# A change to a kernel

A Trainium2 kernel in raw Bass. Each change is traced through the code before it is run; then its result is given, and at the end why.

## The inputs

From the reference program:

~~~python
kernel_name = 'mk_sandwich_d1_jaxref_r4_3895c6'
_drawn_inputs = setup_inputs
def setup_inputs(seed: int=0):
    np.random.seed(seed)
    _w = jnp.asarray
    def _L0_attn_setup():
        import jax, jax.numpy as jnp
        import numpy as np
        import math
        B, S, D = (4, 512, 256)
        H = 16
        HD = D // H
        DL = 64
        LAMBDA_DECAY = 0.01
        key = jax.random.key(seed)
        ks = jax.random.split(key, 8)
        sc = lambda fan_in: 1.0 / math.sqrt(fan_in)
        return {'x': jax.random.normal(ks[0], (B, S, D), dtype=jnp.float32), 'W_q': jax.random.normal(ks[1], (D, D), dtype=jnp.float32) * sc(D), 'W_k': jax.random.normal(ks[2], (D, D), dtype=jnp.float32) * sc(D), 'W_v': jax.random.normal(ks[3], (D, D), dtype=jnp.float32) * sc(D), 'W_o': jax.random.normal(ks[4], (D, D), dtype=jnp.float32) * sc(D), 'W_down_kv': jax.random.normal(ks[5], (D, DL), dtype=jnp.float32) * sc(D), 'W_up_k': jax.random.normal(ks[6], (DL, D), dtype=jnp.float32) * sc(DL), 'W_up_v': jax.random.normal(ks[7], (DL, D), dtype=jnp.float32) * sc(DL)}
    _L0_attn_in = _L0_attn_setup()
    def _L0_ffn_setup():
        import jax, jax.numpy as jnp
        import numpy as np
        HIDDEN = 256
        N_ROUTED = 16
        N_SHARED = 2
        TOP_K = 2
        MID_R = HIDDEN // 4
        MID_S = HIDDEN // 2
        key = jax.random.key(seed)
        ks = jax.random.split(key, 8)
        s = 0.02
        return {'x': jax.random.normal(ks[0], (2, 256, HIDDEN), dtype=jnp.float32), 'router_w': jax.random.normal(ks[1], (HIDDEN, N_ROUTED), dtype=jnp.float32) * s, 'wg_r': jax.random.normal(ks[2], (N_ROUTED, HIDDEN, MID_R), dtype=jnp.float32) * s, 'wu_r': jax.random.normal(ks[3], (N_ROUTED, HIDDEN, MID_R), dtype=jnp.float32) * s, 'wd_r': jax.random.normal(ks[4], (N_ROUTED, MID_R, HIDDEN), dtype=jnp.float32) * s, 'wg_s': jax.random.normal(ks[5], (N_SHARED, HIDDEN, MID_S), dtype=jnp.float32) * s, 'wu_s': jax.random.normal(ks[6], (N_SHARED, HIDDEN, MID_S), dtype=jnp.float32) * s, 'wd_s': jax.random.normal(ks[7], (N_SHARED, MID_S, HIDDEN), dtype=jnp.float32) * s}
    _L0_ffn_in = _L0_ffn_setup()
    _d = {'L0_attn_x': _L0_attn_in['x'], 'L0_attn_W_q': _L0_attn_in['W_q'], 'L0_attn_W_k': _L0_attn_in['W_k'], 'L0_attn_W_v': _L0_attn_in['W_v'], 'L0_attn_W_o': _L0_attn_in['W_o'], 'L0_attn_W_down_kv': _L0_attn_in['W_down_kv'], 'L0_attn_W_up_k': _L0_attn_in['W_up_k'], 'L0_attn_W_up_v': _L0_attn_in['W_up_v'], 'L0_ffn_router_w': _L0_ffn_in['router_w'], 'L0_ffn_wg_r': _L0_ffn_in['wg_r'], 'L0_ffn_wu_r': _L0_ffn_in['wu_r'], 'L0_ffn_wd_r': _L0_ffn_in['wd_r'], 'L0_ffn_wg_s': _L0_ffn_in['wg_s'], 'L0_ffn_wu_s': _L0_ffn_in['wu_s'], 'L0_ffn_wd_s': _L0_ffn_in['wd_s']}
    _x0 = _d['L0_attn_x']
    _d['L0_attn_x'] = jax.random.normal(jax.random.fold_in(jax.random.key(seed), 1), (2, 2048, 256), dtype=_x0.dtype)
    del _x0
    return _d
def setup_inputs(seed=0):
    import zlib
    import numpy as np
    out = dict(_drawn_inputs(seed))
    spreads = {}
    factors = {}
    for name, (base, spread) in spreads.items():
        noise = np.random.default_rng([zlib.crc32(name.encode()), seed]).standard_normal(out[name].shape)
        drawn = base * np.exp(spread * noise) if base else spread * noise
        out[name] = jnp.asarray(drawn.astype(out[name].dtype))
    for name, factor in factors.items():
        out[name] = (out[name] * factor).astype(out[name].dtype)
    return out
~~~

## The kernel

This version passes the check below. Parts that the changes do not touch are left out, as marked.

~~~python
import numpy as np
import concourse.bass as bass
from concourse import mybir
from contextlib import ExitStack
F32 = mybir.dt.float32
U32 = mybir.dt.uint32
I32 = mybir.dt.int32
BF16 = mybir.dt.bfloat16
F32R = mybir.dt.float32r
ALU = mybir.AluOpType
ACT = mybir.ActivationFunctionType
AX = mybir.AxisListType
P = 128
B, S, D = 2, 2048, 256
T = B * S
H, HD = 16, 16
# ... lines 17 to 20 left out
KT = S // P
CH = 512
QC = S // CH
CT = CH // P
NB = T // CH
NE, MR = 16, 64
NSH, MS = 2, 128
HT = (NSH * MS + NE * MR) // P
EPT = P // MR
LN_EPS = 1e-5
TOP_EPS = 1e-9
SAFE = 60.0
STACK_ROWS = 6 * HD
STACK_DMAS = 12
TILE_ROWS = 4 * HD
HALVES_DMAS = 16
BF16_ONES = float(np.array([0x3F803F80], np.uint32).view(np.float32)[0])
PRIME = 2
FLAGS = 936
def aligned(at):
    return (at + 31) // 32 * 32
def emit(nc, io):
    ctx = ExitStack()
    with ctx:
        sb = lambda n, s, d=F32: ctx.enter_context(nc.sbuf_tensor(n, s, d))
        given = []
        def sem(n):
            given.append(nc.alloc_semaphore(n))
            return given[-1]
        ident = sb("ident", [P, P])
        small = sb("small", [P, 2096])
        xT = sb("xT", [P, KD, T])
        V_all = sb("V_all", [P, B * H, KT, HD])
        decay = sb("decay", [P, 2, S])
        w_qk = sb("w_qk", [P, 2, KD, D])
        w_unit = sb("w_unit", [P, 2, KD, P])
        stack_at = aligned(nc.sbuf_base)
        stack = sb("stack", [P, 2, 4, S], BF16)
        part = sb("part", [P, 2, 2, 3, CH], BF16)
        work_at = aligned(nc.sbuf_base)
        work = sb("work", [P, 17408])
        K_st = nc.alloc_sbuf_tensor_at("K_st", [P, 2, 2, S], F32R, offset=stack_at)
        Q_st = nc.alloc_sbuf_tensor_at("Q_st", [P, 2, 2, S // 2], F32R, offset=work_at + 4 * 3 * S)
        ps = ctx.enter_context(nc.psum_tensor("ps", [P, 8, CH], F32))
        dram = lambda n, s: nc.dram_tensor(n, s, F32, kind="Internal").ap()
        attn_dram = dram("attn_dram", [T, D])
        halves_dram = nc.dram_tensor("halves_dram", [4, 2, B * H, HD, S], F32, kind="Internal").ap()
        parts_dram = nc.dram_tensor("parts_dram", [4, 3, B * H, HD, S], BF16, kind="Internal").ap()
        common = dict(nc=nc, io=io, sem=sem, ident=ident, xT=xT, V_all=V_all, decay=decay, small=small,
                      w_qk=w_qk, w_unit=w_unit, stack=stack, part=part, work=work, ps=ps,
                      attn_dram=attn_dram, parts_dram=parts_dram, halves_dram=halves_dram, K_st=K_st, Q_st=Q_st)
        prologue(**common)
        layer(**common, attend=attention)
        flags = small[:, FLAGS:FLAGS + B * H // 2 + 1].bitcast(I32)
        beyond = nc.values_load(flags[0:1, 0:1], min_val=0, max_val=1)
        with nc.If(beyond == 1):
            nc.all_engine_barrier()
            nc.clear_and_free_semaphores(given)
            nc.all_engine_barrier()
            common["sem"] = lambda n: nc.alloc_semaphore("s_" + n)
            prologue_shifted(**common)
            layer(**common, attend=attention_shifted)
def carve(t, at, *shape):
    n = int(np.prod(shape))
    v = t[:, at:at + n]
    names = "abcd"[:len(shape)]
    if len(shape) > 1:
        v = v.rearrange(f"p ({' '.join(names)}) -> p {' '.join(names)}", **{k: s for k, s in zip(names[1:], shape[1:])})
    return v
def diagonal_masks(small):
    return carve(small, 1840, P), carve(small, 1968, P)
def chunk_at(c):
    return slice(c * CH, (c + 1) * CH) if isinstance(c, int) else bass.ds(c * CH, CH)
def store_parts(sp, parts_dram, part, rows, cols, which, done):
    for a in range(2):
        dst = parts_dram[2 * which + a].rearrange("i h d s -> i (h d) s")[:, rows, cols]
        sp.dma_start(dst.rearrange("i r s -> r i s"), part[:, which, a]).then_inc(done, 16)
def load_stack(sp, stack, parts_dram, m, par, done):
    for kind in range(4):
        src = parts_dram[kind].rearrange("i h d s -> i (h d) s")[:, bass.ds(m * HD, HD)]
        for pt, row, count in ((0, 0, 3), (1, 3, 2), (2, 5, 1)):
# ... lines 102 to 109 stand in the diff
def load_halves(sp, K_st, Q_st, halves_dram, m, par, done):
    for a in range(2):
        keys = halves_dram[2 + a].rearrange("i h d s -> i (h d) s")[:, bass.ds(m * HD, HD)]
        queries = halves_dram[a].rearrange("i h d s -> i (h d) s")[:, bass.ds(m * HD, HD)]
        for g in range(2):
            for i in range(2):
                at = g * TILE_ROWS + 2 * HD * i
                src = keys[i:i + 1].to_broadcast([2, HD, S])
                sp.dma_start(K_st[at:at + 2 * HD, par, a, :].bitcast(F32), src).then_inc(done, 16)
                src = queries[:, :, g * (S // 2):(g + 1) * (S // 2)]
                sp.dma_start(Q_st[at:at + 2 * HD, par, a, :].bitcast(F32), src).then_inc(done, 16)
def prologue(nc, io, sem, ident, xT, V_all, decay, small, w_qk, w_unit, K_st, Q_st, work, ps, halves_dram, **_):
    w_k = carve(work, 0, KD, D)
    w_v = carve(work, 512, KD, D)
    w_q = carve(work, 1024, KD, D)
    w_kv = carve(work, 1536, KD, D)
    w_kvT = carve(work, 2048, KD, D)
    w_dn = carve(work, 2560, KD, LAT)
    w_uk = carve(work, 2688, D)
    w_uv = carve(work, 2944, D)
    w_cT = carve(work, 3200, D)
    w_veff = carve(work, 3456, KD, D)
    xin = carve(work, 4096, 4, CT, D)
    xn = carve(work, 8192, 2, CT, D)
    bn = carve(small, 0, NB, CT, 6)
    mv = carve(small, 192, NB, CT, 2)
    ve = carve(small, 256, NB, CT)
    rs = carve(small, 288, NB, CT)
    mhalf = carve(small, 320, CT)
    neg_mean = carve(small, 324, NB, CT)
    shift = carve(small, 356, NB, CT)
    bound = carve(small, 928, 2)
    bound_new = carve(small, 930, 2)
    split = carve(work, 12288, 2, CH)
    part = carve(work, 13312, 2, 2, 2, CH)
    ident_in, w_in, dec_in = sem("ident_in"), sem("w_in"), sem("dec_in")
    x_in = [sem(f"x_in{i}") for i in range(4)]
    kv_sum, kvT_ps, kvT_sb = sem("kv_sum"), sem("kvT_ps"), sem("kvT_sb")
    cT_ps, cT_sb, eff_ps, eff_sb = sem("cT_ps"), sem("cT_sb"), sem("eff_ps"), sem("eff_sb")
    stats, aggr, var_eps, rstd, xn_ready = sem("stats"), sem("aggr"), sem("var_eps"), sem("rstd"), sem("xn_ready")
    proj_ps, proj_free, prep_link, prep_sb, w_set, bound_set, shift_c, stack_in = (sem("p_" + n) for n in (
        "proj_ps", "proj_free", "prep_link", "prep_sb", "w_set", "bound_set", "shift_c", "stack_in"))
    parts_out = [sem(f"p_out{i}") for i in range(2)]
    half_set, xT_ps, xT_sb, v_ps, v_sb = sem("half_set"), sem("xT_ps"), sem("xT_sb"), sem("v_ps"), sem("v_sb")
    x_dram = io["L0_attn_x"].rearrange("b s d -> (b s) d").rearrange("(n j p) d -> n p j d", j=CT, p=P)
    rows = lambda w: w.rearrange("(k p) n -> p k n", p=P)
    with nc.Block() as block:
        @block.sync
        def _(sp):
            sp.dma_start(ident[:, :], io["c_ident"]).then_inc(ident_in, 16)
            for dst, name in ((w_k, "L0_attn_W_k"), (w_v, "L0_attn_W_v"), (w_dn, "L0_attn_W_down_kv"), (w_q, "L0_attn_W_q")):
                sp.dma_start(dst, rows(io[name])).then_inc(w_in, 16)
            sp.dma_start(w_uk[0:LAT], io["L0_attn_W_up_k"]).then_inc(w_in, 16)
            sp.dma_start(w_uv[0:LAT], io["L0_attn_W_up_v"]).then_inc(w_in, 16)
            def load_block(n):
                if n >= 4:
                    sp.wait_ge(xn_ready, n - 3)
                sp.dma_start(xin[:, n % 4], x_dram[n]).then_inc(x_in[n % 4], 16)
            for n in range(4):
                load_block(n)
            for r in range(P // STRIP):
                for sign in range(2):
                    sp.dma_start(decay[STRIP * r:STRIP * (r + 1), sign, :], io["c_decay"][sign]).then_inc(dec_in, 16)
            for mask, dst in enumerate(diagonal_masks(small)):
                sp.dma_start(dst, io["c_diag"][mask]).then_inc(dec_in, 16)
            for n in range(4, NB):
                load_block(n)
            for k in range(2 * QC):
                sp.wait_ge(prep_sb, k + 1)
                c, which = divmod(k, 2)
                store_halves(sp, halves_dram, part, slice(0, P), c, which, parts_out[which])
            for which in range(2):
                sp.wait_ge(parts_out[which], 2 * 16 * QC)
            sp.wait_ge(xn_ready, NB)
            load_halves(sp, K_st, Q_st, halves_dram, 0, 0, stack_in)
            sp.wait_ge(w_in, 6 * 16)
            sp.wait_ge(dec_in, 10 * 16)
            sp.wait_ge(stack_in, 16 * HALVES_DMAS)
        @block.gpsimd
        def _(pool):
# ... lines 190 to 200 left out
        def _(dve):
            def prepare(k):
# ... lines 203 to 210 left out
                nc.vector.tensor_tensor(split[:, 0], src, decay[:, which, chunk_at(c)], ALU.mult)
                nc.vector.tensor_tensor(split[:, 1], src, decay[:, 1 - which, chunk_at(c)], ALU.mult)
# ... lines 213 to 246 left out
        def _(pe):
# ... lines 248 to 271 left out
            for n in range(NB):
# ... lines 273 to 286 left out
                if n < QC:
                    for which in range(2):
# ... lines 289 to 293 left out
                        for k in range(KD):
                            m = nc.tensor.matmul(ps[:, i % 4], w_unit[:, which, k], xT[:, k, n * CH:(n + 1) * CH], start=k == 0, stop=k == KD - 1)
                        m.then_inc(proj_ps, 1)
        @block.scalar
        def _(act):
# ... lines 299 to 310 left out
            for n in range(NB):
                if n < NB - 1:
                    normalise(n + 1)
                for k in range(KD):
                    act.wait_ge(xT_ps, 2 * n + k + 1)
                    nc.scalar.copy(xT[:, k, n * CH:(n + 1) * CH], ps[:, 4 + k, :]).then_inc(xT_sb, 1)
# ... lines 317 to 322 left out
def attention(nc, sem, ident, xT, V_all, decay, small, w_qk, w_unit, K_st, Q_st, work, ps, attn_dram, halves_dram, first_block, **_):
    probs = carve(work, 0, 3, S)
    Vg = carve(work, 10240, 2, KT, STRIP)
    O_sb = carve(work, 11264, CH)
    att = carve(work, 11776, KT, 2 * HD)
    split = carve(work, 12288, 2, CH)
    part = carve(work, 13312, 2, 2, 2, CH)
# ... lines 330 to 338 left out
    names = ("vg w proj_ps proj_free prep_link prep_sb sc_ps masked exp_done pv_done o_sb oT_ps rden_sb att_sb").split()
    s_ = {n: sem("a_" + n) for n in names}
    s_.update(att_out=sem("a_att_out"), stk0=sem("a_stk0"), stk1=sem("a_stk1"), out0=sem("a_out0"), out1=sem("a_out1"))
    vg_set, bd_all, bd_link, flag = sem("vg_set"), sem("a_bd_all"), sem("a_bd_link"), sem("a_flag")
    wait = lambda eng, name, v: eng.wait_ge(s_[name], v + PRIME)
    prime = lambda eng, *ns: [eng.sem_inc(s_[n], PRIME) for n in ns]
    NSTEP = KT
    HALF = S // 2
# ... lines 347 to 351 left out
    chunk = lambda c: slice(c * CH, (c + 1) * CH)
    def cut(lo, hi):
        while lo < hi:
            end = min(hi, (lo // CH + 1) * CH)
            yield lo, end
            lo = end
    def score_pieces(kt, half):
        a, z = half * HALF, (half + 1) * HALF
        own = kt * P
        for lo, hi in cut(a, min(z, own)):
            yield lo, hi - lo, RISE
        for lo, hi in cut(max(a, own), z):
            yield lo, hi - lo, FALL
    def half_of(s, half):
        return 2 * ((2 * s + half) % (ACC // 2))
    def halves_done(n, s, half):
        h = 2 * s + half
        return n * NHALF + (h - 1 if h < 2 else h - 2)
# ... lines 370 to 373 left out
    def own_block(s):
        at = s * P % HALF
        bank = half_of(s, s * P // HALF) + at // CH
        return ps[:, bank, at % CH:at % CH + P]
# ... lines 378 to 384 left out
    with nc.Block() as block:
        @block.sync
        def _(sp):
            def store_att(it):
                wait(sp, "att_sb", 2 * it + 2)
                dst = attn_dram.rearrange("(b t p) (u d) -> b u p t d", b=B, p=P, d=2 * HD)
                sp.dma_start(dst[bass.ds(it // (H // 2), 1), bass.ds(it % (H // 2), 1)].rearrange("b u p t d -> p (b u t) d"), att).then_inc(s_["att_out"], 16)
            def pair(it, prep, first, last):
                for par in range(2):
                    n = it * 2 + par
                    end = last and par
                    if par == 1 and prep:
                        for which in range(2):
                            wait(sp, "prep_sb", 2 * it + which + 1)
                            store_halves(sp, halves_dram, part, bass.ds((it // PPU + 1) * P, P), it % PPU, which, s_[f"out{which}"])
                    if not end:
                        wait(sp, "sc_ps", n * NHALF)
# ... lines 402 to 404 left out
                        load_halves(sp, K_st, Q_st, halves_dram, n + 1, 1 - par, s_[f"stk{1 - par}"])
                    if par == 0 and not first:
                        store_att(it - 1)
                    if end:
# ... lines 409 to 412 left out
                        wait(sp, "sc_ps", n * NHALF)
                        first_block["weights"](sp, 0)
            pairs(sp, pair)
            wait(sp, "sc_ps", B * H * NHALF)
# ... lines 417 to 420 left out
        def _(pool):
            first_block["gpsimd_start"](pool)
            prime(pool, "vg", "w", "att_out", "stk0", "stk1", "out0", "out1")
            def values(m, par):
                nc.gpsimd.tensor_copy(Vg[:, par, :, 0:HD], V_all[:, bass.ds(m, 1)].rearrange("p o k d -> p (o k) d")).then_inc(s_["vg"], 1)
            def weights(half):
                nc.gpsimd.tensor_copy(w_unit[:, :, :, :], w_qk[:, :, :, bass.ds(half * P, P)]).then_inc(s_["w"], 1)
# ... lines 428 to 432 left out
            def pair(it, prep, first, last):
                for par in range(2):
# ... lines 435 to 441 left out
                    else:
                        wait(pool, "prep_sb", PREPS)
                        nc.gpsimd.tensor_tensor(after_bd, bound[:, 0:1], bound[:, 1:2], ALU.mult)
                        nc.gpsimd.partition_all_reduce(bound_all, bound, P, bass.bass_isa.ReduceOp.max).then_inc(bd_all, 1)
                        first_block["first_factors"](pool, 0)
                        first_block["second_factors"](pool, 0)
            pairs(pool, pair)
        @block.vector
        def _(dve):
            first_block["vector_start"](dve)
            prime(dve, *"proj_free prep_link prep_sb masked o_sb rden_sb att_sb".split())
            def mask(n, s):
                wait(dve, "sc_ps", n * NHALF + 2 * s + s * P // HALF + 1)
                nc.vector.tensor_tensor(own_block(s), own_block(s), dmask, ALU.mult).then_inc(s_["masked"], 1)
            def prepare(piece, c, which, k, bank):
                at = chunk_at(c)
                pt = part[:, which]
                if piece == 0:
                    wait(dve, "prep_sb", k)
                    wait(dve, "proj_ps", k + 1)
                    wait(dve, f"out{which}", k // 2 * 32)
                    nc.vector.tensor_tensor(split[:, 0], ps[:, bank], decay[:, which, at], ALU.mult)
                    nc.vector.tensor_tensor(split[:, 1], ps[:, bank], decay[:, 1 - which, at], ALU.mult)
                elif piece == 1:
                    nc.vector.tensor_reduce(bound_new[:, which:which + 1], ps[:, bank], AX.X, ALU.max, apply_absolute_value=True).then_inc(s_["proj_free"], 1)
                    wait(dve, "proj_free", k + 1)
                    nc.vector.tensor_tensor(bound[:, which:which + 1], bound[:, which:which + 1], bound_new[:, which:which + 1], ALU.max)
                    nc.vector.tensor_copy(pt[:, :, 0].bitcast(F32R), split).then_inc(s_["prep_link"], 1)
                elif piece == 2:
                    wait(dve, "prep_link", k + 1)
                    nc.vector.tensor_tensor(pt[:, :, 1].bitcast(F32R), split, pt[:, :, 0], ALU.subtract).then_inc(s_["prep_sb"], 1)
            def copy_sums(m, par):
                wait(dve, "pv_done", (m + 1) * NSTEP)
                nc.vector.tensor_copy(O_sb, ps[:, ACC + par]).then_inc(s_["o_sb"], 1)
            def normalise(m, par):
                wait(dve, "oT_ps", m + 1)
                oT = ps[:, ACC + par].rearrange("p (j c d) -> p j c d", j=CT, c=QC)
                nc.vector.reciprocal(rden, oT[:, :, :, HD]).then_inc(s_["rden_sb"], 1)
                wait(dve, "rden_sb", m + 1)
                if par == 0:
                    wait(dve, "att_out", m // 2 * 16)
                dst = att[:, :, par * HD:(par + 1) * HD].rearrange("p (c j) d -> p j c d", c=QC)
                nc.vector.tensor_tensor(dst, oT[:, :, :, 0:HD], rden.unsqueeze(3).to_broadcast([P, CT, QC, HD]),
                                        ALU.mult).then_inc(s_["att_sb"], 1)
            def set_flag():
                dve.wait_ge(bd_all, 1)
                nc.vector.tensor_tensor(bound_new[:, 0:1], bound_all[:, 0:1], bound_all[:, 1:2], ALU.mult).then_inc(bd_link, 1)
                dve.wait_ge(bd_link, 1)
                nc.vector.tensor_scalar(flags[:, 0:1], bound_new[:, 0:1], SAFE, None, ALU.is_gt).then_inc(flag, 1)
            def pair(it, prep, first, last):
                for par in range(2):
                    n = it * 2 + par
                    idle = ACC + 1 - par
                    for s in range(NSTEP):
                        mask(n, s)
                        if s == 2 and not (first and par == 0):
                            copy_sums(n - 1, 1 - par)
                        if s == 5 and not (first and par == 0):
                            normalise(n - 1, 1 - par)
                        if prep and par == 0 and s >= 8 and s < 11:
                            prepare(s - 8, it % PPU, 0, 2 * it, idle)
                        if prep and par == 0 and s >= 12 and s < 15:
                            prepare(s - 12, it % PPU, 1, 2 * it + 1, idle)
                        if last and par:
                            if s == 7:
                                set_flag()
                                first_block["constants"](dve)
                            if s == 11:
                                first_block["first_statistics"](dve, 0)
                            if s == 12:
                                first_block["first_norm"](dve, 0)
                            if s == 13:
                                first_block["second_statistics"](dve, 0)
            pairs(dve, pair)
            copy_sums(B * H - 1, 1)
            normalise(B * H - 1, 1)
            first_block["top_two"](dve, 0)
        @block.tensor
        def _(pe):
            first_block["tensor_start"](pe)
            prime(pe, *"proj_ps sc_ps pv_done oT_ps".split())
            def project(at, which, bank):
                for k in range(KD):
# ... lines 525 to 539 stand in the diff
                    m = nc.tensor.matmul(ps[STRIP * c:STRIP * (c + 1), ACC + par], Vg[:, par, s], probs[:, probs_of(par, s), chunk(c)],
                                         start=s == 0, stop=s == NSTEP - 1, skip_group_check=True)
                m.then_inc(s_["pv_done"], 1)
            def transposes(m, par):
                wait(pe, "o_sb", m + 1)
                for j in range(CT):
                    i = nc.tensor.transpose(ps[:, ACC + par, j * P:(j + 1) * P], O_sb[:, j * P:(j + 1) * P], ident[:, :])
                i.then_inc(s_["oT_ps"], 1)
            def pair(it, prep, first, last):
                for par in range(2):
                    n = it * 2 + par
                    idle = ACC + 1 - par
                    end = last and par
                    wait(pe, "vg", n + 1)
# ... lines 554 to 565 stand in the diff
                            at = ((it // PPU + 1) // KD) * S + (it % PPU) * CH
                            if s == 7:
                                wait(pe, "w", it + 1)
                                if not first:
                                    wait(pe, "att_sb", n)
                                project(at, 0, idle)
                            if s == 11:
                                wait(pe, "proj_free", 2 * it + 1)
                                project(at, 1, idle)
                        if end:
                            if s == 7:
                                wait(pe, "att_sb", n)
                                first_block["constants"](pe)
                            if 7 <= s < 11:
                                first_block["router"](pe, 0, first_block["T1"] + s - 7)
                            if s == 15:
                                for k in range(KD):
                                    first_block["router"](pe, 0, first_block["T2"] + k)
            pairs(pe, pair)
            for s in (NSTEP - 2, NSTEP - 1):
                products(1, B * H - 1, s)
            first_block["router"](pe, 0, first_block["LG"])
            transposes(B * H - 1, 1)
            first_block["router"](pe, 0, first_block["CT_"])
        @block.scalar
        def _(act):
            first_block["scalar_start"](act)
            prime(act, "exp_done")
            def pair(it, prep, first, last):
                for par in range(2):
                    n = it * 2 + par
                    for s in range(NSTEP):
                        for half in range(2):
                            if half == s * P // HALF:
                                wait(act, "masked", n * NSTEP + s + 1)
                            else:
                                wait(act, "sc_ps", n * NHALF + 2 * s + half + 1)
                            if half == 0:
                                wait(act, "pv_done", tiles_done(par, n, s))
                            src = ps[:, half_of(s, half):half_of(s, half) + 2].rearrange("p a b -> p (a b)")
                            nc.scalar.activation(probs[:, probs_of(par, s), half * HALF:(half + 1) * HALF], src, ACT.Exp,
                                                 scale=SCALE).then_inc(s_["exp_done"], 1)
                        if last and par:
                            if s == 7:
                                for which in range(2):
                                    wait(act, f"out{which}", (NPAIR // PPU - 1) * (32 * QC))
                            if 7 <= s < 11:
                                first_block["copy_out"](act, 0, first_block["T1"] + s - 7)
                            if s == 14:
                                first_block["second_norm"](act, 0)
            pairs(act, pair)
            for k in range(KD):
                first_block["copy_out"](act, 0, first_block["T2"] + k)
            first_block["copy_out"](act, 0, first_block["LG"])
            first_block["exps"](act, 0)
            first_block["keep_x1"](act, 0)
            first_block["copy_out"](act, 0, first_block["CT_"])
def prologue_shifted(nc, io, sem, ident, xT, V_all, decay, small, w_qk, w_unit, stack, part, work, ps, parts_dram, **_):
    w_k = carve(work, 0, KD, D)
    w_v = carve(work, 512, KD, D)
    w_q = carve(work, 1024, KD, D)
    w_kv = carve(work, 1536, KD, D)
    w_kvT = carve(work, 2048, KD, D)
    w_dn = carve(work, 2560, KD, LAT)
    w_uk = carve(work, 2688, D)
    w_uv = carve(work, 2944, D)
    w_cT = carve(work, 3200, D)
    w_veff = carve(work, 3456, KD, D)
    xin = carve(work, 4096, 4, CT, D)
    xn = carve(work, 8192, 2, CT, D)
    bn = carve(small, 0, NB, CT, 6)
    mv = carve(small, 192, NB, CT, 2)
    ve = carve(small, 256, NB, CT)
    rs = carve(small, 288, NB, CT)
    mhalf = carve(small, 320, CT)
    neg_mean = carve(small, 324, NB, CT)
    shift = carve(small, 356, NB, CT)
    bound = carve(small, 928, 2)
    bound_new = carve(small, 930, 2)
    split = carve(work, 12288, 2, CH)
# ... lines 646 to 656 left out
    with nc.Block() as block:
        @block.sync
        def _(sp):
# ... lines 660 to 677 left out
            for k in range(2 * QC):
                sp.wait_ge(prep_sb, k + 1)
                c, which = divmod(k, 2)
                store_parts(sp, parts_dram, part, slice(0, P), chunk_at(c), which, parts_out[which])
# ... lines 682 to 708 left out
        def _(dve):
            def prepare(k):
# ... lines 711 to 718 left out
                nc.vector.tensor_tensor(split[:, 0], src, decay[:, which, chunk_at(c)], ALU.mult)
                nc.vector.tensor_tensor(split[:, 1], src, decay[:, 1 - which, chunk_at(c)], ALU.mult)
# ... lines 721 to 758 left out
        def _(pe):
# ... lines 760 to 783 left out
            for n in range(NB):
# ... lines 785 to 798 left out
                if n < QC:
                    for which in range(2):
# ... lines 801 to 805 left out
                        for k in range(KD):
                            m = nc.tensor.matmul(ps[:, i % 4], w_unit[:, which, k], xT[:, k, n * CH:(n + 1) * CH], start=k == 0, stop=k == KD - 1)
                        m.then_inc(proj_ps, 1)
        @block.scalar
        def _(act):
# ... lines 811 to 822 left out
            for n in range(NB):
                if n < NB - 1:
                    normalise(n + 1)
                for k in range(KD):
                    act.wait_ge(xT_ps, 2 * n + k + 1)
                    nc.scalar.copy(xT[:, k, n * CH:(n + 1) * CH], ps[:, 4 + k, :]).then_inc(xT_sb, 1)
# ... lines 829 to 834 left out
def attention_shifted(nc, sem, ident, xT, V_all, decay, small, w_qk, w_unit, stack, part, work, ps, attn_dram, parts_dram, first_block, **_):
    probs = carve(work, 0, 3, S)
    diag_s = carve(work, 6144, 2, S)
    Vg = carve(work, 10240, 2, KT, STRIP)
    O_sb = carve(work, 11264, CH)
    att = carve(work, 11776, KT, 2 * HD)
    split = carve(work, 12288, 2, CH)
# ... lines 842 to 856 left out
    names = ("vg w proj_ps proj_free prep_link prep_sb sc_ps exp_done pv_done o_sb oT_ps rden_sb att_sb d_ps d_sb "
             "mx_ps mx_mul mx_red mx_all mx_neg mxT_ps mx_link mx_part mx_rows z_ps z_add bd bd_link bd_all flag dg dexp").split()
    s_ = {n: sem("a_" + n) for n in names}
    s_.update(att_out=sem("a_att_out"), stk0=sem("a_stk0"), stk1=sem("a_stk1"), out0=sem("a_out0"), out1=sem("a_out1"))
    vg_set, mneg_set = sem("vg_set"), sem("mneg_set")
    wait = lambda eng, name, v: eng.wait_ge(s_[name], v + PRIME)
    prime = lambda eng, *ns: [eng.sem_inc(s_[n], PRIME) for n in ns]
    NSTEP = KT
    HALF = S // 2
# ... lines 866 to 870 left out
    chunk = lambda c: slice(c * CH, (c + 1) * CH)
    def guarded(eng, slot, body, counts):
        eng.wait_ge(mneg_set, 1)
        wait(eng, "flag", slot + 1)
        flag = eng.value_load(flags[0:1, slot:slot + 1] if isinstance(slot, int) else flags[0:1, bass.ds(slot, 1)], min_val=0, max_val=1)
# ... lines 876 to 880 left out
    def cut(lo, hi):
        while lo < hi:
            end = min(hi, (lo // CH + 1) * CH)
            yield lo, end
            lo = end
    def score_pieces(kt, half):
        a, z = half * HALF, (half + 1) * HALF
        for lo, hi in cut(a, min(z, kt * P)):
            yield lo, hi - lo, QU, KU
        for lo, hi in cut(max(a, kt * P + P), z):
            yield lo, hi - lo, QL, KL
    def half_of(s, half):
        return 2 * ((2 * s + half) % (ACC // 2))
    def halves_read(n, s, half):
        h = 2 * s + half
# ... lines 896 to 907 left out
    with nc.Block() as block:
        @block.sync
        def _(sp):
            def store_att(it):
                wait(sp, "att_sb", 2 * it + 2)
                dst = attn_dram.rearrange("(b t p) (u d) -> b u p t d", b=B, p=P, d=2 * HD)
                sp.dma_start(dst[bass.ds(it // (H // 2), 1), bass.ds(it % (H // 2), 1)].rearrange("b u p t d -> p (b u t) d"), att).then_inc(s_["att_out"], 16)
# ... lines 915 to 921 left out
            def pair(it, prep, first, last):
                for par in range(2):
                    n = it * 2 + par
                    end = last and par
                    if not end:
                        wait(sp, "sc_ps", n * NHALF)
# ... lines 928 to 933 left out
                    if end:
# ... lines 935 to 938 left out
                        wait(sp, "sc_ps", n * NHALF)
                        first_block["weights"](sp, 0)
                    if par == 0 and prep:
                        for which in range(2):
                            wait(sp, "prep_sb", 2 * it + which + 1)
                            store_parts(sp, parts_dram, part, bass.ds((it // PPU + 1) * P, P), chunk_at(it % PPU), which, s_[f"out{which}"])
# ... lines 945 to 947 left out
            wait(sp, "sc_ps", B * H * NHALF)
# ... lines 949 to 952 left out
        def _(pool):
            first_block["gpsimd_start"](pool)
            prime(pool, "dg", "bd_all", "vg", "w", "att_out", "stk0", "stk1", "out0", "out1", "mx_rows")
            def values(m, par):
                nc.gpsimd.tensor_copy(Vg[:, par, :, 0:HD], V_all[:, bass.ds(m, 1)].rearrange("p o k d -> p (o k) d")).then_inc(s_["vg"], 1)
            def weights(half):
                nc.gpsimd.tensor_copy(w_unit[:, :, :, :], w_qk[:, :, :, bass.ds(half * P, P)]).then_inc(s_["w"], 1)
            def bounds(slot):
                wait(pool, "bd", slot + 1)
                nc.gpsimd.tensor_tensor(after_bd, bound[:, 0:1], bound[:, 1:2], ALU.mult)
                nc.gpsimd.partition_all_reduce(bound_all, bound, P, bass.bass_isa.ReduceOp.max).then_inc(s_["bd_all"], 1)
# ... lines 964 to 970 left out
            def place_diagonal(n, par, kt):
# ... lines 972 to 974 left out
                at = slice(kt * P, (kt + 1) * P)
# ... lines 976 to 995 left out
        def _(dve):
            first_block["vector_start"](dve)
            prime(dve, *"proj_free prep_link prep_sb o_sb rden_sb att_sb d_sb mx_mul mx_red mx_all mx_neg mx_link mx_part z_add bd bd_link flag".split())
            def prepare(c, which, k, bank):
                at = slice(c * CH, (c + 1) * CH) if isinstance(c, int) else bass.ds(c * CH, CH)
# ... lines 1001 to 1016 left out
            def set_flag(slot):
# ... lines 1018 to 1020 left out
                at = flags[:, slot:slot + 1] if isinstance(slot, int) else flags[:, bass.ds(slot, 1)]
# ... lines 1022 to 1034 left out
            def diagonals(m, par, bank):
                if not isinstance(m, int) or m > 1:
# ... lines 1037 to 1042 left out
            def maxima(m, par, bank):
# ... lines 1044 to 1056 left out
                if not isinstance(m, int) or m:
# ... lines 1058 to 1100 left out
        def _(pe):
            first_block["tensor_start"](pe)
            prime(pe, *"proj_ps sc_ps pv_done oT_ps d_ps mx_ps mxT_ps z_ps".split())
            def project(at, which, bank):
                for k in range(KD):
                    m = nc.tensor.matmul(ps[:, bank], w_unit[:, which, k], xT[:, k, at:at + CH] if isinstance(at, int) else xT[:, k, bass.ds(at, CH)],
                                         start=k == 0, stop=k == KD - 1)
                m.then_inc(s_["proj_ps"], 1)
            def scores(par, n, s, half):
                wait(pe, "exp_done", halves_read(n, s, half))
                for q0, w, q, k in score_pieces(s, half):
                    m = nc.tensor.matmul(ps[:, half_of(s, half) + q0 // CH % 2, q0 % CH:q0 % CH + w],
                                         stack[0:ROWS + 3, par, k, s * P:(s + 1) * P],
                                         stack[0:ROWS + 3, par, q, q0:q0 + w], start=True, stop=True)
                m.then_inc(s_["sc_ps"], 1)
            def products(par, n, s):
                wait(pe, "dg", n * KT + s + 1)
                wait(pe, "exp_done", n * NHALF + 2 * s + 2)
# ... lines 1119 to 1133 left out
            def maxima(m, par, bank):
                for t in range(KT):
                    for kc in range(QC):
                        if t or kc:
                            wait(pe, "mx_red", m * (KT * QC) + t * QC + kc)
                        lo, hi = kc * CH, (kc + 1) * CH
# ... lines 1140 to 1161 left out
            def pair(it, prep, first, last):
                for par in range(2):
# ... lines 1164 to 1167 left out
                    for s in range(NSTEP):
                        scores(par, n, s, 0)
# ... lines 1170 to 1173 left out
                        scores(par, n, s, 1)
                        if s == 2 and not (first and par == 0):
                            transposes(n - 1, 1 - par)
                        if par == 0 and prep:
                            at = ((it // PPU + 1) // KD) * S + (it % PPU) * CH
# ... lines 1179 to 1211 left out
        def _(act):
            first_block["scalar_start"](act)
            prime(act, "exp_done", "dexp")
            def pair(it, prep, first, last):
                for par in range(2):
# ... lines 1217 to 1220 left out
                    for s in range(NSTEP):
                        for half in range(2):
                            wait(act, "sc_ps", n * NHALF + 2 * s + half + 1)
                            if half == 0:
                                wait(act, "pv_done", buffer_used(par, n, s))
                            src = ps[:, half_of(s, half):half_of(s, half) + 2].rearrange("p a b -> p (a b)")
                            a, z = half * HALF, (half + 1) * HALF
# ... lines 1228 to 1231 left out
                            e.then_inc(s_["exp_done"], 1)
# ... lines 1233 to 1239 left out
def layer(nc, io, sem, ident, xT, V_all, decay, small, w_qk, w_unit, stack, part, work, ps, attn_dram, attend, **rest):
# ... lines 1241 to 1250 left out
    hid = carve(work, 0, HT, CH)
    gate = carve(work, 5120, 2, CH)
# ... lines 1253 to 1257 left out
    aT, x2s = carve(work, 15360, KD, CH), carve(work, 16384, KD, CH)
# ... lines 1259 to 1273 left out
    s_ = {n: sem("f_" + n) for n in names}
    out_done = [sem(f"out_done{i}") for i in range(2)]
    wait = lambda eng, name, v: eng.wait_ge(s_[name], v + PRIME)
# ... lines 1277 to 1285 left out
    tiles_at = lambda n: slice(n * CT, (n + 1) * CT) if isinstance(n, int) else bass.ds(n * CT, CT)
    block_of = lambda ap, n: ap[:, bass.ds(n, 1)].rearrange("p o j d -> p (o j) d")
# ... lines 1288 to 1290 left out
    def load_up(sp, i, k):
        r, s = (("L0_ffn_wg_r", "L0_ffn_wg_s"), ("L0_ffn_wu_r", "L0_ffn_wu_s"))[i]
        rows = slice(k * P, (k + 1) * P)
# ... lines 1294 to 1311 left out
    def copy_out(act, r, use):
# ... lines 1313 to 1320 left out
        elif use < LG:
            nc.scalar.copy(x2s[:, use - T2], ps[:, R])
            e = nc.scalar.copy(xT[:, use - T2, chunk_at(r)], ps[:, R])
        elif use == LG:
            e = nc.scalar.copy(lg, ps[:, R, 0:CT * NE].rearrange("p (j e) -> p j e", j=CT))
        else:
            e = nc.scalar.copy(combT[:, chunk_at(r)], ps[0:3 * NE, R])
# ... lines 1328 to 1339 left out
        bank = ps[:, R]
# ... lines 1341 to 1393 left out
    def top_two(dve, r):
# ... lines 1395 to 1417 left out
        for i in range(2):
            at = slice(i * NE, (i + 1) * NE)
# ... lines 1420 to 1431 left out
    def sync_weights(sp, half):
        if half == 0:
# ... lines 1434 to 1440 left out
        for par in range(2):
# ... lines 1442 to 1501 left out
    with nc.Block() as block:
# ... lines 1503 to 1549 left out
        def _(pe):
            pe.wait_ge(c_in, 4 * 16)
            pe.wait_ge(ffn_in, 16 * (4 * KD))
            def body(n, par, r):
                x = lambda k: xT[:, k, chunk_at(n)]
                slot = lambda use: router(pe, r, use) if r is not None else None
                wait(pe, "r_cp", n * USES + CT_)
                for h in range(HT):
# ... lines 1558 to 1569 left out
                    if h >= NSH:
                        nc.tensor.matmul(ps[:, C], sel[:, h - NSH], combT[:, chunk_at(n)], start=True, stop=True).then_inc(c_ps, 1)
# ... lines 1572 to 1634 left out
def constants():
    t = np.arange(S, dtype=np.float64) - S // 2
    decay = np.exp(np.array([-DECAY, DECAY])[:, None, None] * np.broadcast_to(t, (STRIP, S)))
# ... lines 1638 to 1645 left out
def kernel(**inputs):
# ... lines 1647 to 1652 left out
    for name, a in [(n, _np.ascontiguousarray(inputs[n])) for n in _INS] + list(constants().items()):
        arrays[f"in_{name}"] = a
        io[name] = nc.dram_tensor(f"in_{name}", a.shape, _mybir.dt.from_np(a.dtype), kind="ExternalInput").ap()
    io["out"] = nc.dram_tensor("out_0", (B, S, D), _mybir.dt.float32, kind="ExternalOutput").ap()
# ... lines 1657 to 1659 left out
~~~

## The check

Each version is built for the chip and then run in the instruction-level simulator with its race detector on. The run must end, and the outputs must be finite and agree with the reference within bounds. A version can fail by a data race, a semaphore race, a deadlock, NaN or inf, wrong values, a read of memory that it has not written, or a refusal by the build. The simulator fills memory that was never written with NaN and refuses most reads of bytes that still belong to an earlier tile.

## Change 1, to the kernel above

~~~diff
--- before.py
+++ after.py
@@ -102,8 +102,7 @@
             parts = src[pt:pt + 1].to_broadcast([count, HD, S]) if kind < 2 else src[0:count]
             sp.dma_start(stack[row * HD:(row + count) * HD, par, kind, :], parts).then_inc(done, 16)
 def store_halves(sp, halves_dram, part, rows, c, which, done):
-    at = (c % 2) * (S // 2) + (c // 2) * CH if which == 0 else c * CH
-    cols = slice(at, at + CH) if isinstance(at, int) else bass.ds(at, CH)
+    cols = chunk_at(c)
     for a in range(2):
         dst = halves_dram[2 * which + a].rearrange("i h d s -> i (h d) s")[:, rows, cols]
         sp.dma_start(dst.rearrange("i r s -> r i s"), part[:, which, a]).then_inc(done, 16)
@@ -525,15 +524,19 @@
                     m = nc.tensor.matmul(ps[:, bank], w_unit[:, which, k], xT[:, k, at:at + CH] if isinstance(at, int) else xT[:, k, bass.ds(at, CH)],
                                          start=k == 0, stop=k == KD - 1)
                 m.then_inc(s_["proj_ps"], 1)
-            def scores(par, n, s, half):
-                wait(pe, "exp_done", halves_done(n, s, half))
-                for q0, w, a in score_pieces(s, half):
-                    c = q0 // CH
-                    tile = slice(c % 2 * TILE_ROWS, (c % 2 + 1) * TILE_ROWS)
-                    at = c // 2 * CH + q0 % CH
-                    m = nc.tensor.matmul(ps[:, half_of(s, half) + c % 2, q0 % CH:q0 % CH + w],
-                                         K_st[tile, par, a, s * P:(s + 1) * P], Q_st[tile, par, a, at:at + w], start=True, stop=True)
-                m.then_inc(s_["sc_ps"], 1)
+            def scores(par, n, s):
+                wait(pe, "exp_done", halves_done(n, s, 1))
+                halves = [list(score_pieces(s, half)) for half in range(2)]
+                for i in range(max(map(len, halves))):
+                    for half in range(2):
+                        if i < len(halves[half]):
+                            q0, w, a = halves[half][i]
+                            tile = slice(half * TILE_ROWS, (half + 1) * TILE_ROWS)
+                            m = nc.tensor.matmul(ps[:, half_of(s, half) + q0 // CH % 2, q0 % CH:q0 % CH + w],
+                                                 K_st[tile, par, a, s * P:(s + 1) * P], Q_st[tile, par, a, q0 % HALF:q0 % HALF + w],
+                                                 start=True, stop=True)
+                            if i == len(halves[half]) - 1:
+                                m.then_inc(s_["sc_ps"], 1)
             def products(par, n, s):
                 wait(pe, "exp_done", n * NHALF + 2 * s + 2)
                 for c in range(QC):
@@ -554,12 +557,11 @@
                     if not (first and par == 0):
                         wait(pe, "stk" + str(par), (it + par) * (16 * HALVES_DMAS))
                     for s in range(NSTEP):
-                        scores(par, n, s, 0)
+                        scores(par, n, s)
                         if s >= 2:
                             products(par, n, s - 2)
                         elif not (first and par == 0):
                             products(1 - par, n - 1, NSTEP - 2 + s)
-                        scores(par, n, s, 1)
                         if s == 4 and not (first and par == 0):
                             transposes(n - 1, 1 - par)
                         if par == 0 and prep:
~~~

### Trace

1. The diff, hunk by hunk.
 - `store_halves`: the query column permutation goes and `cols = chunk_at(c)` serves both kinds. It touches `halves_dram`.
 - `scores`: one call now does both halves of a step, waits once on `exp_done`, interleaves the pieces of the two halves, picks the row tile by `half`, reads `Q_st` at `q0 % HALF`, and increments `sc_ps` on each half's last piece. It touches `ps` banks below `ACC`, `K_st`, `Q_st`, `exp_done` and `sc_ps`.
 - `pair` on the tensor engine: `scores(par, n, s)` comes before `products`, and the second call is gone.

2. Layout of the queries. `load_halves` fills tile g, rows `g * TILE_ROWS` onward, from `queries[:, :, g * (S // 2):(g + 1) * (S // 2)]`. Before, tile 0 held chunks 0 and 2. Now the DRAM is in natural order, so tile 0 holds columns 0..1023 and tile 1 holds 1024..2047. A piece with q0 = 1536 is in half 1: tile 1, rows 64..127, column 1536 % 1024 = 512. That holds query 1536. A piece with q0 = 640 reads tile 0, column 640. Keys are full length in both tiles, and `K_st[..., s * P:(s + 1) * P]` is unchanged. The prologue passes an int c and the attention block passes `it % PPU`. `chunk_at` returns a slice for one and `bass.ds` for the other, and its own body covers both. The layout closes.

3. Operands. Both tile ranges start at partition 0 or 64 with 64 rows. The widest piece is 512 columns inside one bank, since `cut` breaks at multiples of CH. The destination bank is `half_of(s, half) + q0 // CH % 2`: q0 = 1024 gives +0 and 1536 gives +1. The operands are legal.

4. Row tiles in one bank. The Trainium skill's PSUM page warns that two TensorE writes from different row tiles into one bank and quadrant collide. Can adjacent matmuls do that? The line giving ACC is left out. The accumulators use `ACC + par` of eight banks and `idle = ACC + 1 - par`, so ACC = 6 fits, giving three slots of two banks. At step 1, half 0 has h = 2, slot 2, banks 4 and 5; half 1 has h = 3, slot 0, banks 0 and 1. The two halves of one step never share a slot. Reuse by a later step goes through the `exp_done` wait, examined next.

5. Slot reuse. `halves_done(n, s, 1)` with h = 2s + 1 gives n·NHALF + 0 at s = 0, and n·NHALF + 2s − 1 later. NHALF fits 32, two per step.
 - Half 0 at step s ≥ 2 reuses the slot of h = 2s − 3, needing 2s − 2 exponentials. 2s − 1 covers it.
 - Half 1 at s ≥ 1 reuses the slot of h = 2s − 2, needing exactly 2s − 1.
 - At s = 0 all of the previous head's exponentials are awaited. At s = 1, slot 2 was last used by h = 29 of the previous head, also covered.
 The counts close, provided each exponential itself waits for complete scores.

6. Deadlock. `scores(s)` needs the exponential of step s − 1, half 0. That needs the scores of s − 1, already issued, its mask if s − 1 < 8, and a free `probs` buffer. With three buffers, step s − 1 needs the products of s − 4. `products(s - 3)` was issued in the previous trip. Across a head, scores(1) needs exp(0), which can need at most the previous head's `products(..., 14)`, issued in trip 0 after scores(0). scores(2) needs exp(1), which can need products 15, issued in trip 1. No cycle appears in the printed waits.

7. Order of the `sc_ps` increments. Consumers attach meaning to the count:
 - `mask`: `wait(dve, "sc_ps", n * NHALF + 2 * s + s * P // HALF + 1)`
 - scalar engine: `wait(act, "sc_ps", n * NHALF + 2 * s + half + 1)`
 Both take increment 2s + 1 to be half 0 and 2s + 2 to be half 1. Does the interleave keep that? Pieces by hand:
 - s = 0: half 0 gives (0,512), (512,512); half 1 gives (1024,512), (1536,512). Order is h0, h1, h0+inc, h1+inc. Good.
 - s = 1: half 0, own = 128, gives (0,128,RISE), (128,384,FALL), (512,512,FALL), three pieces. Half 1 gives two. Order is h0, h1, h0, h1+inc, h0+inc. Half 1 increments first.
 - s = 4: own = 512 gives two and two. Good.
 - s = 5: half 0 gives (0,512,RISE), (512,128,RISE), (640,384,FALL), three pieces. Half 1 increments first again.
 - s = 8: two and two. s = 9: half 0 has two, half 1 has three, so half 0 increments first. s = 15 is the same as 9. Good.
 The inverted steps are s = 1, 2, 3, 5, 6, 7.

8. Does the inversion reach a reader? Head 0, step 1, counts above PRIME: after step 0 the count is 2. Half 1's second matmul brings 3. `mask(0, 1)` waits for 3 and starts. Its block is `ps[:, 4, 128:256]`, written by the second half-0 piece, which precedes half 1's last matmul, and matmuls complete in program order. So this mask reads finished data, though the third piece is in flight in bank 5.
 The scalar engine for half 0 at s = 1 has half == s·P // HALF == 0, so it takes the `masked` branch: `wait(act, "masked", n * NSTEP + s + 1)`, with no `sc_ps` wait of its own. It then reads `ps[:, 4:6]`, including bank 5, columns 512..1023 of the half. The third piece writes those bytes and its increment is number 4. Nothing in mask → masked → exp waits for 4. Earlier scalar waits reach only 2. The `pv_done` wait for this step concerns earlier products, which precede these scores on the tensor queue. The read is unordered with the write.

9. Step 5 is more direct. Half 0 has h = 10, slot 1, banks 2 and 3. `own_block(5)` is bank 3, columns 128..255. It is written only by piece (640,384,FALL), the third. `mask(0, 5)` waits for 2·5 + 1 = 11, met by half 1's increment, and reads and rewrites that block in place while the matmul may still be writing it. It can lose the mask or multiply old contents, and is also a same-bank access by two engines.

10. Remaining waits. Half 1 at s < 8 waits for 2s + 2, after both increments. Sync waits `n * NHALF`, reached when step 15 finishes, half 1 last. All `sc_ps` increments after priming come from one queue in one order, so this is a wrong meaning of a count rather than a semaphore race.

11. Weighing. Layout, slot reuse and progress close. The inverted increments at s = 1 leave the half-0 exponential's read of bank 5 unordered with the third matmul, on every schedule, and it is the first fault met. Steps 5 to 7 add the mask on unfinished scores. Wrong values might follow, but the race detector meets the unordered pair first. The forecast is a data race in PSUM.

Verdict before the run: it fails with a data race (chance of passing: 3 in 100).

### Result

The version failed with a data race.

~~~text
PsumBankConflict: PSUM bank conflict (core 0): Activation READ(ps) and the earlier PE WRITE(ps) both use PSUM bank 5, partitions 0-31, and nothing orders them: the earlier instruction is PE instruction #163 and engine Activation is only synchronized with PE instructions through #162.
Prior Instruction I-1967 :  PE Matmult out=[dt.float32@ps_set+2560:[[4096, 128], [1, 512]]] in=[dt.float32r@Q_st_50_set+512:[[4096, 64], [1, 512]], dt.float32r@K_st_49_set+128:[[8192, 64], [1, 128]]] start_tensor_calc=True stop_tensor_calc=True tile_size=(64, 128) tile_position=(0, 0)  update:S[a_sc_ps]++1
Current Instruction I-3815 : ACT Activation wait:S[a_pv_done]>=2 out=[dt.float32@work_set+2048:[[17408, 128], [1, 1024]]] in=[dt.float32@ps_set+2048:[[4096, 128], [1, 1024]], 0, 0.0625, 0] func=ActivationFunctionType.Exp  update:S[a_exp_done]++1
~~~

## Trying a fix

Step 8 found this: PE #163 is step 1's third half-0 piece (K_st+128, Q_st+512, ps+2560, bank 5), and #162 is half 1's last. A repair must increment for half 0 first; aligning both piece lists at their ends does so in all six inverted steps.

~~~diff
--- before.py
+++ after.py
@@ -528,13 +528,14 @@
                 wait(pe, "exp_done", halves_done(n, s, 1))
                 halves = [list(score_pieces(s, half)) for half in range(2)]
-                for i in range(max(map(len, halves))):
+                trips = max(map(len, halves))
+                for i in range(trips):
                     for half in range(2):
-                        if i < len(halves[half]):
-                            q0, w, a = halves[half][i]
+                        if i >= trips - len(halves[half]):
+                            q0, w, a = halves[half][i - trips]
                             tile = slice(half * TILE_ROWS, (half + 1) * TILE_ROWS)
                             m = nc.tensor.matmul(ps[:, half_of(s, half) + q0 // CH % 2, q0 % CH:q0 % CH + w],
                                                  K_st[tile, par, a, s * P:(s + 1) * P], Q_st[tile, par, a, q0 % HALF:q0 % HALF + w],
                                                  start=True, stop=True)
-                            if i == len(halves[half]) - 1:
+                            if i == trips - 1:
                                 m.then_inc(s_["sc_ps"], 1)
             def products(par, n, s):
~~~

Both halves now end in the last trip, half 0 before half 1, so count 2s + 1 covers every half-0 piece and 2s + 2 every half-1 piece. Each half still increments once, and the tiles still use separate banks. Steps 9 to 15 now begin with half 1, but the shared exp_done wait precedes both halves. The remaining risk is a fault in left-out lines that the race hid, which seems small. Chance of passing: 90 in 100.

The patched version passed the check.

The passing run confirms that the race is gone in the simulator; the patched version was not run on a chip. The patch cures the fault: it reorders matmuls and adds no wait. It gives up one alternation of tiles in each inverted step. The forecast's "Steps 9 to 15 now begin with half 1" is false for step 12, which has two pieces against two and begins with half 0. Its "A repair must increment for half 0 first" is too strict: by the printed waits, a `mask` that waited for the second increment in the inverted steps would also order the reads, though that was not tried.

## Why change 1 failed

The deciding rule is in the code: a count in `sc_ps` stands for a half only while the increments come in the order in which the readers number them. Before the change `scores(par, n, s, 0)` issued all its pieces, then came any `products` call, then `scores(par, n, s, 1)`, so half 0 incremented first whatever its number of pieces.

A chip lacks this order too. The Trainium skill's PSUM page says that a TensorE write meeting a ScalarE read in one bank and quadrant is not arbitrated, raises an error and mostly corrupts the read. Whether the two overlap in time on a chip was not run.

The trace in hindsight. The forecast of the first run was right, and steps 7 and 8 decided it. One sentence of step 8 is wrong without changing its finding: in head 0 the `pv_done` wait at step 1 concerns no products, since the message shows it waiting for 2, which is `PRIME`. Step 4 inferred ACC = 6, step 5 inferred that NHALF is 32, and step 6 relied on the left-out `tiles_done` and `probs_of`; the patched version's pass supports their findings only in the simulator. Step 9's second fault, `mask(0, 5)` on a block in bank 3 that the third piece writes, is gone in the patched version: that piece now precedes half 1's last piece and carries increment 11 itself. The same holds at steps 6 and 7.

To carry over. When two groups of instructions that share one counting semaphore are interleaved, list the order of their increments at each step and check that every count a reader waits for is reached only after all the writes that it reads, including readers that wait only through another engine.
